# Embedding-table GRU over token sequences with tied-embedding output logits

A Trainium2 kernel in raw Bass, and a series of changes to it. Each change is traced through the code, then its result is given.

The kernel first multiplies every embedding row by the input weights, transposing rows through `x_ps`, splitting them into high and low float32r parts, and storing the products in the DRAM tensor `gate_table`. The recurrence then runs in blocks `g = k * QS + q`: Pool gathers table rows into `gathered`, the tensor engine sums them with the recurrent products in `z_ps`, `r_ps` and `c_ps`, ScalarE applies the gates, and VectorE updates `state` and its two parts. While the first two lanes of the batch run, the transposed embedding is built in `embT_hi` and `embT_lo`; later phases interleave logit matmuls for finished lanes with the remaining recurrence. Every engine has its own program, and only semaphore counts order them: one gather semaphore per slot `q`, running counts such as `s_rec`, `s_scaled` and `s_turned` per block, and `s_out` and `s_last` for reuse of the `logits` buffers.

## The inputs

The reference program's inputs, by name, type and shape:

~~~text
r_input_ids: int32 [2048, 50]
r_input_mask: int32 [2048, 50]
L0_rec_emb_table: float32 [12501, 128]
L0_rec_gru_kernel: float32 [128, 384]
L0_rec_gru_rec_kernel: float32 [128, 384]
L0_rec_gru_bias: float32 [2, 384]
~~~

## The kernel

This version passes the check below.

~~~python
from contextlib import ExitStack
import concourse.bass as bass
from concourse import mybir
F32 = mybir.dt.float32
F32R = mybir.dt.float32r
I32 = mybir.dt.int32
U32 = mybir.dt.uint32
ALU = mybir.AluOpType
ACT = mybir.ActivationFunctionType
AX = mybir.AxisListType
P = 128
LANE = 512
CHUNK = 512
BANK = 512
BIG = 1.0e30
HUGE = 3.0e38
def gru_logits(nc, ids, mask, emb, w_in, w_rec, bias, out):
    B, T = ids.shape
    V, H = emb.shape
    G = 3 * H
    NT = B // P
    LANES = B // LANE
    TPL = LANE // P
    HALF = LANE // 2
    SETS = 2
    QS = 4
    FULL = V // CHUNK
    REST = V - FULL * CHUNK
    TPC = CHUNK // P
    VP = V + V % 2
    SLOTS = 4
    ROUNDS = FULL // SLOTS
    WHOLE = [(j, P) for j in range(TPC)]
    RAGGED = [(j, min(P, REST - j * P)) for j in range((REST + P - 1) // P)]
    BUFFERS = 8
    UPQ = BUFFERS // QS
    lanes = [(lane, 0, LANE) for lane in range(LANES)]
    half_a, half_b = (3, 0, HALF), (3, HALF, HALF)
    FIRST = [lanes[0], lanes[1], lanes[0], lanes[1]]
    SECOND = [lanes[2], half_a, lanes[2], half_b]
    THIRD = [half_a, half_b, half_a, half_b]
    K2 = T // 2
    K3 = 2 * K2
    K4 = K3 + T // 4
    BLOCKS = QS * K4 + 2
    assert H == P and LANES == 4 and T % 4 == 2 and UPQ == 2
    assert K2 == FULL + 1
    assert FULL % SLOTS == 0 and FULL == 2 * (K4 - K3)
    def tiles_of(blk):
        return blk[2] // P
    def phase_of(k):
        return FIRST if k < K2 else SECOND if k < K3 else THIRD
    def gathers(k, q):
        return sum(16 * tiles_of(phase_of(j)[q]) for j in range(k))
    table = nc.dram_tensor("gate_table", [V + 1, G], F32).ap()
    out_v = out.rearrange("(p n) v -> p n v", n=NT)
    with ExitStack() as ctx:
        def sb(name, shape, dt=F32):
            return ctx.enter_context(nc.sbuf_tensor(name, shape, dt))
        def psum(name, shape):
            return ctx.enter_context(nc.psum_tensor(name, shape, F32))
        def sem(name):
            return ctx.enter_context(nc.semaphore(name))
        ident = sb("ident", [P, P], F32R)
        w_in_sb = sb("w_in_sb", [P, G])
        w_in_hi = sb("w_in_hi", [P, G], F32R)
        w_in_lo = sb("w_in_lo", [P, G], F32R)
        w_rec_sb = sb("w_rec_sb", [P, G])
        w_rec_hi = sb("w_rec_hi", [P, G], F32R)
        w_rec_lo = sb("w_rec_lo", [P, G], F32R)
        bias_sb = sb("bias_sb", [P, 2, 3])
        zr_bias = sb("zr_bias", [P, 2])
        warm = sb("warm", [P, SETS])
        nan_row = sb("nan_row", [P, NT])
        index = sb("index", [P, BLOCKS, TPL], U32)
        index_now = sb("index_now", [P, QS, TPL], U32)
        gathered = sb("gathered", [P, QS, TPL, G], F32R)
        state = sb("state", [P, LANES, LANE])
        state_hi = sb("state_hi", [P, LANES, LANE], F32R)
        state_lo = sb("state_lo", [P, LANES, LANE], F32R)
        gates = sb("gates", [P, 3, SETS, LANE])
        kept = sb("kept", [P, SETS, LANE])
        emb_rows = sb("emb_rows", [P, SLOTS, TPC, H])
        embT_hi = sb("embT_hi", [P, VP], F32R)
        embT_lo = sb("embT_lo", [P, VP], F32R)
        logits = sb("logits", [P, BUFFERS, CHUNK])
        length = sb("length", [P, NT])
        last = sb("last", [P, NT])
        wrap = sb("wrap", [P, NT])
        bad = sb("bad", [P, NT])
        z_sb, r_sb, cand = gates[:, 0], gates[:, 1], gates[:, 2]
        table_rows = gates[:].rearrange("p a b c -> p (a b c)").rearrange("p (k n g) -> p k n g", k=2, n=TPC)
        rowsT_hi = state_hi[:, 2:4]
        rowsT_lo = state_lo[:, 2:4]
        freeze_row = state[0:1, 2, 0:G]
        scratch = logits[:].rearrange("p n v -> p (n v)")
        ids_sb = scratch[:, 0:NT * T].bitcast(I32)
        mask_sb = scratch[:, NT * T:2 * NT * T].bitcast(I32)
        row_f = scratch[:, 2 * NT * T:3 * NT * T]
        flag_f = scratch[:, 3 * NT * T:4 * NT * T]
        t_int = scratch[:, 4 * NT * T:(4 * NT + 1) * T].bitcast(I32)
        t_f32 = scratch[:, (4 * NT + 1) * T:(4 * NT + 2) * T]
        z_ps = psum("z_ps", [P, SETS, BANK])
        r_ps = psum("r_ps", [P, SETS, BANK])
        c_ps = psum("c_ps", [P, SETS, BANK])
        x_ps = psum("x_ps", [P, 2, CHUNK])
        s_ids = sem("s_ids")
        s_w_in = sem("s_w_in")
        s_small = sem("s_small")
        s_zeroed = sem("s_zeroed")
        s_ident = sem("s_ident")
        s_iota = sem("s_iota")
        s_bias = sem("s_bias")
        s_w_in_parts = sem("s_w_in_parts")
        s_w_rec_parts = sem("s_w_rec_parts")
        s_math = sem("s_math")
        s_freeze_row = sem("s_freeze_row")
        s_freeze_out = sem("s_freeze_out")
        s_emb = [sem(f"s_emb{s}") for s in range(SLOTS)]
        s_rowsT_ps = sem("s_rowsT_ps")
        s_rowsT_hi = sem("s_rowsT_hi")
        s_rowsT_lo = sem("s_rowsT_lo")
        s_proj = sem("s_proj")
        s_proj_dve = sem("s_proj_dve")
        s_proj_act = sem("s_proj_act")
        s_table = [sem(f"s_table{k}") for k in range(2)]
        s_index = [sem(f"s_index{q}") for q in range(QS)]
        s_go = sem("s_go")
        s_gather = [sem(f"s_gather{q}") for q in range(QS)]
        s_turned = sem("s_turned")
        s_rec = sem("s_rec")
        s_z_in = sem("s_z_in")
        s_r = sem("s_r")
        s_z = sem("s_z")
        s_scaled = sem("s_scaled")
        s_cand = sem("s_cand")
        s_kept = sem("s_kept")
        s_new = sem("s_new")
        s_start = sem("s_start")
        s_state = sem("s_state")
        s_state_hi = sem("s_state_hi")
        s_state_lo = sem("s_state_lo")
        s_rows = sem("s_rows")
        s_rowsT = sem("s_rowsT")
        s_hi = sem("s_hi")
        s_lo = sem("s_lo")
        s_unit = sem("s_unit")
        s_copied = [sem(f"s_copied{b}") for b in range(2)]
        s_out = [sem(f"s_out{q}") for q in range(QS)]
        s_last = [sem(f"s_last{n}") for n in range(BUFFERS)]
        UNITS2 = 2 * TPL * (FULL + 1)
        UNITS3 = 3 * TPL * (FULL + 1)
        PUTS = [K4 - K2 + (q < 2) for q in range(QS)]
        def emb_chunk(chunk):
            return emb[bass.ds(chunk * CHUNK, CHUNK), :].rearrange("(n p) h -> p n h", p=P)
        def ragged_rows(j, m):
            return slice(FULL * CHUNK + j * P, FULL * CHUNK + j * P + m)
        block = ctx.enter_context(nc.Block())
        @block.sync
        def _(sp):
            sp.dma_start(w_in_sb[:], w_in).then_inc(s_w_in, 16)
            for s in range(SLOTS):
                sp.dma_start(emb_rows[:, s], emb_chunk(s)).then_inc(s_emb[s], 16)
            sp.dma_start(ids_sb, ids.rearrange("(p n) t -> p (n t)", n=NT)).then_inc(s_ids, 16)
            sp.dma_start(mask_sb, mask.rearrange("(p n) t -> p (n t)", n=NT)).then_inc(s_ids, 16)
            sp.dma_start(w_rec_sb[:], w_rec).then_inc(s_small, 16)
            with nc.allow_non_contiguous_dma(reason="768 words of bias, once"):
                for k in range(2):
                    sp.dma_start(bias_sb[:, k, :], bias[k].rearrange("(g p) -> p g", p=P)).then_inc(s_small, 16)
            sp.wait_ge(s_freeze_row, 2)
            sp.dma_start(table[V:V + 1, :], freeze_row).then_inc(s_freeze_out, 16)
            def store_rows(chunk, k):
                sp.wait_ge(s_proj_dve, (chunk + 1) * (TPC // 2))
                sp.wait_ge(s_proj_act, (chunk + 1) * (TPC // 2))
                sp.dma_start(table[bass.ds(chunk * CHUNK, CHUNK), :].rearrange("(n p) g -> p n g", p=P),
                             table_rows[:, k]).then_inc(s_table[k], 16)
            with sp.Fori(0, ROUNDS - 1) as i:
                for s in range(SLOTS):
                    sp.wait_ge(s_rowsT_ps, SLOTS * i + s + 1)
                    sp.dma_start(emb_rows[:, s], emb_chunk(SLOTS * i + (SLOTS + s))).then_inc(s_emb[s], 16)
                    store_rows(SLOTS * i + s, s % 2)
            sp.wait_ge(s_rowsT_ps, FULL - SLOTS + 1)
            for j, m in RAGGED:
                sp.dma_start(emb_rows[0:m, 0, j, :], emb[ragged_rows(j, m), :]).then_inc(s_emb[0], 16)
            for s in range(SLOTS):
                store_rows(FULL - SLOTS + s, s % 2)
            sp.wait_ge(s_proj_dve, FULL * (TPC // 2) + 1)
            sp.wait_ge(s_proj_act, FULL * (TPC // 2) + 1)
            for j, m in RAGGED:
                sp.dma_start(table[ragged_rows(j, m), :], table_rows[0:m, 0, j, :]).then_inc(s_table[0], 16)
            def place_index(k, q, blk, done):
                if done is not None:
                    sp.wait_ge(s_gather[q], done)
                n = tiles_of(blk)
                sp.dma_start(index_now[:, q, 0:n],
                             index[:, bass.ds(QS * k + q, 1), 0:n].rearrange("p a n -> p (a n)")).then_inc(s_index[q], 16)
            def place_next(k0, k, q):
                blk = phase_of(k0)[q]
                place_index(k + 1, q, blk, (k - (k0 - 1)) * (16 * tiles_of(blk)) + gathers(k0, q))
            def put(k, q, n, v0, width):
                for j in range(UPQ):
                    sp.wait_ge(s_copied[j], (k - K2) * QS + q + 1)
                sp.dma_start(out_v[:, n:n + UPQ, bass.ds(v0, width)],
                             logits[:, q * UPQ:(q + 1) * UPQ, 0:width]).then_inc(s_out[q], 16)
            sp.wait_ge(s_math, MATH_STEPS)
            for q in range(QS):
                place_index(0, q, FIRST[q], None)
            sp.wait_ge(s_rowsT_ps, FULL + 1)
            for j, m in RAGGED:
                sp.dma_start(emb_rows[0:m, 0, j, :], emb[ragged_rows(j, m), :]).then_inc(s_rows, 16)
            for q in range(QS):
                place_next(0, 0, q)
            with sp.Fori(1, K2 - 1) as k:
                sp.wait_ge(s_rowsT, k)
                sp.dma_start(emb_rows[:, 0], emb_chunk(k - 1)).then_inc(s_rows, 16)
                for q in range(QS):
                    place_next(0, k, q)
            sp.wait_ge(s_rowsT, K2 - 1)
            sp.dma_start(emb_rows[:, 0], emb_chunk(K2 - 2)).then_inc(s_rows, 16)
            for q in range(QS):
                place_index(K2, q, SECOND[q], gathers(K2, q))
            for q in range(QS):
                place_next(K2, K2, q)
                put(K2, q, q * UPQ, FULL * CHUNK, REST)
            with sp.Fori(1, K3 - K2 - 1) as i:
                for q in range(QS):
                    place_next(K2, i + K2, q)
                    put(i + K2, q, q * UPQ, (i - 1) * CHUNK, CHUNK)
            for q in range(QS):
                place_index(K3, q, THIRD[q], gathers(K3, q))
                put(K3 - 1, q, q * UPQ, (K3 - K2 - 2) * CHUNK, CHUNK)
            with sp.Fori(0, K4 - K3 - 1) as i:
                for q in range(QS):
                    place_next(K3, i + K3, q)
                    put(i + K3, q, 2 * TPL + (q % 2) * UPQ, (2 * i + q // 2) * CHUNK, CHUNK)
            for q in range(QS):
                if q < 2:
                    place_next(K3, K4 - 1, q)
                put(K4 - 1, q, 2 * TPL + (q % 2) * UPQ, (FULL - 2 + q // 2) * CHUNK, CHUNK)
            for q in range(2):
                put(K4, q, 2 * TPL + q * UPQ, FULL * CHUNK, REST)
            def put_last(i, u, v0, width):
                n = (u + UNITS3) % BUFFERS
                tile = 3 * TPL + u % TPL
                sp.wait_ge(s_copied[u % 2], i * (BUFFERS // 2) + (UNITS3 + u) // 2 + 1)
                sp.dma_start(out_v[:, tile:tile + 1, bass.ds(v0, width)], logits[:, n:n + 1, 0:width]).then_inc(s_last[n], 16)
            with sp.Fori(0, FULL // 2) as i:
                for u in range(BUFFERS):
                    put_last(i, u, (2 * i + u // TPL) * CHUNK, CHUNK)
            for u in range(TPL):
                put_last(FULL // 2, u, FULL * CHUNK, REST)
            for q in range(QS):
                sp.wait_ge(s_out[q], 16 * PUTS[q])
            for n in range(BUFFERS):
                more = (n - UNITS3) % BUFFERS < TPL
                sp.wait_ge(s_last[n], 16 * (FULL // 2 + more))
        @block.gpsimd
        def _(pool):
            nc.gpsimd.memset(ident[:].bitcast(F32), 0.0).then_inc(s_zeroed, 1)
            nc.gpsimd.iota(t_int, pattern=[[1, T]], base=0, channel_multiplier=0).then_inc(s_iota, 1)
            pool.wait_ge(s_zeroed, 1)
            nc.gpsimd.affine_select(out=ident[:], in_=ident[:].bitcast(F32), compare_op=ALU.not_equal, fill=1.0, base=0,
                                    pattern=[[-1, P]], channel_multiplier=1).then_inc(s_ident, 1)
            if VP > V:
                nc.gpsimd.memset(embT_hi[:, V:VP].bitcast(F32), 0.0)
                nc.gpsimd.memset(embT_lo[:, V:VP].bitcast(F32), 0.0)
            for lane in range(2):
                nc.gpsimd.memset(state[:, lane], 0.0)
                nc.gpsimd.memset(state_hi[:, lane].bitcast(F32), 0.0)
                nc.gpsimd.memset(state_lo[:, lane].bitcast(F32), 0.0).then_inc(s_start, 1)
            pool.wait_ge(s_table[0], 16 * (FULL // 2 + len(RAGGED)))
            pool.wait_ge(s_table[1], 16 * (FULL // 2))
            pool.wait_ge(s_freeze_out, 16)
            def gather(k, q, blk, first=False):
                if not first:
                    pool.wait_ge(s_turned, (k - 1) * QS + q + 1)
                pool.wait_ge(s_index[q], 16 * (k + 1))
                pool.sem_inc(s_go, 1)
                for n in range(tiles_of(blk)):
                    nc.gpsimd.indirect_dma_start(
                        gathered[:, q, n, :].bitcast(F32), None, table,
                        bass.IndirectOffsetOnAxis(ap=index_now[:, q, n:n + 1], axis=0)).then_inc(s_gather[q], 16)
            for q in range(QS):
                gather(0, q, FIRST[q], first=True)
            with pool.Fori(1, K2) as k:
                for q in range(QS):
                    gather(k, q, FIRST[q])
            with pool.Fori(K2, K3) as k:
                for q in range(QS):
                    gather(k, q, SECOND[q])
            with pool.Fori(K3, K4) as k:
                for q in range(QS):
                    gather(k, q, THIRD[q])
            for q in range(2):
                gather(K4, q, THIRD[q])
        @block.tensor
        def _(pe):
            pe.wait_ge(s_ident, 1)
            def turn_rows(bank, slot, tiles):
                for j, m in tiles:
                    turned = nc.tensor.transpose(x_ps[:, bank, j * P:j * P + m], emb_rows[0:m, slot, j, :],
                                                 ident[0:m, 0:m].bitcast(F32))
                return turned
            def transpose_rows(c, s, landed, tiles=WHOLE, first=False):
                pe.wait_ge(s_emb[s], 16 * landed)
                if not first:
                    pe.wait_ge(s_rowsT_lo, c - 1)
                turn_rows(s % 2, s, tiles).then_inc(s_rowsT_ps, 1)
            def project(c, k, tiles=WHOLE, first=False):
                pe.wait_ge(s_rowsT_lo, c + 1)
                for j, m in tiles:
                    if not first:
                        pe.wait_ge((s_proj_dve, s_proj_act)[j % 2], c * (TPC // 2) + j // 2 - 1)
                    bank = (z_ps, r_ps)[j // 2][0:m, j % 2, 0:G]
                    high = rowsT_hi[:, k, j * P:j * P + m]
                    low = rowsT_lo[:, k, j * P:j * P + m]
                    nc.tensor.matmul(bank, high, w_in_hi[:], start=True, stop=False)
                    nc.tensor.matmul(bank, high, w_in_lo[:], start=False, stop=False)
                    nc.tensor.matmul(bank, low, w_in_hi[:], start=False, stop=True).then_inc(s_proj, 1)
            transpose_rows(0, 0, 1, first=True)
            transpose_rows(1, 1, 1, first=True)
            pe.wait_ge(s_w_in_parts, 2)
            project(0, 0, first=True)
            for s in range(1, SLOTS):
                transpose_rows(s + 1, (s + 1) % SLOTS, 1 + (s + 1) // SLOTS)
                project(s, s % 2)
            with pe.Fori(1, ROUNDS - 1) as i:
                for s in range(SLOTS):
                    transpose_rows(SLOTS * i + (s + 1), (s + 1) % SLOTS, i + (1 + (s + 1) // SLOTS))
                    project(SLOTS * i + s, s % 2)
            for s in range(SLOTS - 1):
                transpose_rows(FULL - SLOTS + s + 1, s + 1, ROUNDS)
                project(FULL - SLOTS + s, s % 2)
            transpose_rows(FULL, 0, ROUNDS + len(RAGGED), tiles=RAGGED)
            project(FULL - 1, 1)
            project(FULL, 0, tiles=RAGGED)
            pe.wait_ge(s_w_rec_parts, 2)
            pe.wait_ge(s_proj_dve, FULL * (TPC // 2) + 1)
            pe.wait_ge(s_proj_act, FULL * (TPC // 2) + 1)
            def add_rows(bank, blk, q, gate, first):
                for n in range(tiles_of(blk)):
                    turned = nc.tensor.matmul(bank[:, n * P:(n + 1) * P].bitcast(F32R), gathered[:, q, n, gate * H:(gate + 1) * H],
                                              ident[:], is_transpose=True, start=(first and n == 0), stop=True,
                                              skip_group_check=True)
                return turned
            def add_high(bank, high, gate, first):
                cols = slice(gate * H, (gate + 1) * H)
                nc.tensor.matmul(bank, w_rec_hi[:, cols], high, start=first, stop=True, skip_group_check=True)
                return nc.tensor.matmul(bank, w_rec_lo[:, cols], high, start=False, stop=True, skip_group_check=True)
            def add_low(bank, low, gate):
                return nc.tensor.matmul(bank, w_rec_hi[:, gate * H:(gate + 1) * H], low, start=False, stop=True,
                                        skip_group_check=True)
            def finish(g, q, blk):
                pe.wait_ge(s_scaled, g + 1)
                add_rows(c_ps[:, q % SETS, 0:blk[2]], blk, q, 2, False).then_inc(s_turned, 1)
            def step(k, q, blk, behind, done, meanwhile=(), start=False, started=None):
                g = k * QS + q
                lane, c0, width = blk
                high = state_hi[:, lane, c0:c0 + width]
                low = state_lo[:, lane, c0:c0 + width]
                z_bank, r_bank, c_bank = (t[:, q % SETS, 0:width] for t in (z_ps, r_ps, c_ps))
                pe.wait_ge(s_z, g + 1)
                if started is not None:
                    pe.wait_ge(s_start, started)
                if not start:
                    pe.wait_ge(s_state_hi, g + 1 - SETS)
                add_high(r_bank, high, 1, True)
                add_high(c_bank, high, 2, True)
                if behind is not None:
                    finish(g - 1, (q - 1) % QS, behind)
                pe.wait_ge(s_gather[q], done)
                add_rows(r_bank, blk, q, 1, False)
                if not start:
                    pe.wait_ge(s_state_lo, g + 1 - SETS)
                add_low(r_bank, low, 1).then_inc(s_rec, 1)
                add_low(c_bank, low, 2).then_inc(s_rec, 1)
                add_rows(z_bank, blk, q, 0, True)
                add_high(z_bank, high, 0, False)
                add_low(z_bank, low, 0).then_inc(s_z_in, 1)
                for work in meanwhile:
                    work()
            def landed(k0, k, q):
                return (k - (k0 - 1)) * (16 * tiles_of(phase_of(k0)[q])) + gathers(k0, q)
            def vocabulary(n, copied, tiles):
                def work():
                    pe.wait_ge(s_rows, n)
                    if copied is not None:
                        pe.wait_ge(s_lo, copied)
                    turn_rows(0, 0, tiles).then_inc(s_rowsT, 1)
                return work
            def unit(tile, copies, parity, v0, width, bank):
                if copies is None:
                    pe.wait_ge(s_lo, FULL + 1)
                else:
                    pe.wait_ge(s_copied[parity], copies)
                even = width + width % 2
                lane, n = tile // TPL, tile % TPL
                high = state_hi[:, lane, n * P:(n + 1) * P]
                low = state_lo[:, lane, n * P:(n + 1) * P]
                nc.tensor.matmul(bank[:, 0:even], high, embT_hi[:, bass.ds(v0, even)], start=True, stop=False)
                nc.tensor.matmul(bank[:, 0:even], high, embT_lo[:, bass.ds(v0, even)], start=False, stop=False)
                nc.tensor.matmul(bank[:, 0:even], low, embT_hi[:, bass.ds(v0, even)],
                                 start=False, stop=True).then_inc(s_unit, 1)
            def units(k, q, tile, v0, width, first=False):
                def work():
                    for j in range(UPQ):
                        unit(tile + j, None if first else (k - K2) * QS + q, j, v0, width, x_ps[:, j])
                return [work]
            for q in range(QS):
                step(0, q, FIRST[q], FIRST[q - 1] if q else None, landed(0, 0, q), [vocabulary(16 * len(RAGGED), None, RAGGED)] if q == 0 else (),
                     start=(q < SETS), started=2)
            with pe.Fori(1, K2) as k:
                for q in range(QS):
                    step(k, q, FIRST[q], FIRST[q - 1], landed(0, k, q),
                         [vocabulary(16 * k + 16 * len(RAGGED), k, WHOLE)] if q == 0 else ())
            for q in range(QS):
                step(K2, q, SECOND[q], SECOND[q - 1] if q else FIRST[QS - 1], landed(K2, K2, q),
                     units(K2, q, q * UPQ, FULL * CHUNK, REST, first=(q == 0)), started=4)
            with pe.Fori(1, K3 - K2) as i:
                for q in range(QS):
                    step(i + K2, q, SECOND[q], SECOND[q - 1], landed(K2, i + K2, q),
                         units(i + K2, q, q * UPQ, (i - 1) * CHUNK, CHUNK))
            with pe.Fori(0, K4 - K3) as i:
                for q in range(QS):
                    step(i + K3, q, THIRD[q], THIRD[q - 1], landed(K3, i + K3, q),
                         units(i + K3, q, 2 * TPL + (q % 2) * UPQ, (2 * i + q // 2) * CHUNK, CHUNK))
            for q in range(2):
                step(K4, q, THIRD[q], THIRD[q - 1], landed(K3, K4, q), units(K4, q, 2 * TPL + q * UPQ, FULL * CHUNK, REST))
            finish(BLOCKS - 1, 1, THIRD[1])
            def last_units(i, v0, count, width, first=False):
                for u in range(count):
                    if first and u == 0:
                        pe.wait_ge(s_state_lo, BLOCKS - 1)
                    if first and u == 2:
                        pe.wait_ge(s_state_lo, BLOCKS)
                    back = 0 if first and u < 2 else 1
                    unit(3 * TPL + u % TPL, i * (BUFFERS // 2) + (UNITS3 // 2 + u // 2 - back), u % 2,
                         v0 + u // TPL * CHUNK, width, (x_ps, z_ps)[u % 4 // 2][:, u % 2])
            last_units(0, 0, BUFFERS, CHUNK, first=True)
            with pe.Fori(1, FULL // 2) as i:
                last_units(i, 2 * i * CHUNK, BUFFERS, CHUNK)
            last_units(FULL // 2, FULL * CHUNK, TPL, REST)
        def last_unit(i, u):
            tile = 3 * TPL + u % TPL
            return ((x_ps, z_ps)[u % 4 // 2][:, u % 2], (u + UNITS3) % BUFFERS, nan_row[:, tile:tile + 1])
        @block.scalar
        def _(act):
            def table_high(c, k, first=False):
                act.wait_ge(s_rowsT_ps, c + 1)
                if not first:
                    act.wait_ge(s_proj, (c - 1) * TPC)
                nc.scalar.copy(rowsT_hi[:, k], x_ps[:, k]).then_inc(s_rowsT_hi, 1)
            def table_tiles(c, k, stored, tiles=TPC, width=CHUNK):
                for j in range(1, tiles, 2):
                    act.wait_ge(s_proj, c * TPC + j + 1)
                    if stored is not None and j == 1:
                        act.wait_ge(s_table[k], 16 * stored)
                    m = min(P, width - j * P)
                    nc.scalar.copy(table_rows[0:m, k, j, :], (z_ps, r_ps)[j // 2][0:m, 1, 0:G]).then_inc(s_proj_act, 1)
            table_high(0, 0, first=True)
            table_high(1, 1, first=True)
            table_tiles(0, 0, None)
            table_high(2, 0)
            table_tiles(1, 1, None)
            with act.Fori(1, FULL // 2) as i:
                table_high(2 * i + 1, 1)
                table_tiles(2 * i, 0, i)
                table_high(2 * i + 2, 0)
                table_tiles(2 * i + 1, 1, i)
            table_tiles(FULL, 0, FULL // 2, tiles=len(RAGGED), width=REST)
            act.wait_ge(s_bias, 1)
            for b in range(SETS):
                nc.scalar.activation(warm[:, b:b + 1], zr_bias[:, b:b + 1], ACT.Sigmoid).then_inc(s_z, 1)
            def gate(k, q, blk, meanwhile=None):
                g = k * QS + q
                b, width = q % SETS, blk[2]
                act.wait_ge(s_rec, 2 * g + 1)
                nc.scalar.activation(r_sb[:, b, 0:width], r_ps[:, b, 0:width], ACT.Sigmoid, bias=zr_bias[:, 1:2]).then_inc(s_r, 1)
                act.wait_ge(s_z_in, g + 1)
                nc.scalar.activation(z_sb[:, b, 0:width], z_ps[:, b, 0:width], ACT.Sigmoid, bias=zr_bias[:, 0:1]).then_inc(s_z, 1)
                if meanwhile is not None:
                    meanwhile()
                act.wait_ge(s_turned, g + 1)
                nc.scalar.activation(cand[:, b, 0:width], c_ps[:, b, 0:width], ACT.Tanh, bias=bias_sb[:, 0, 2:3]).then_inc(s_cand, 1)
            def high_part(n, v0, width):
                def work():
                    act.wait_ge(s_rowsT, n)
                    nc.scalar.copy(embT_hi[:, bass.ds(v0, width)], x_ps[:, 0, 0:width]).then_inc(s_hi, 1)
                return work
            def copy_units(k, q, tile, width, first=False):
                def work():
                    for j in range(UPQ):
                        act.wait_ge(s_unit, (k - K2) * (QS * UPQ) + q * UPQ + j + 1)
                        if not first:
                            act.wait_ge(s_out[q], 16 * (k - K2))
                        nc.scalar.activation(logits[:, q * UPQ + j, 0:width], x_ps[:, j, 0:width], ACT.Identity,
                                             bias=nan_row[:, tile + j:tile + j + 1]).then_inc(s_copied[j], 1)
                return work
            for q in range(QS):
                gate(0, q, FIRST[q], high_part(1, FULL * CHUNK, REST) if q == 0 else None)
            with act.Fori(1, K2) as k:
                for q in range(QS):
                    gate(k, q, FIRST[q], high_part(k + 1, (k - 1) * CHUNK, CHUNK) if q == 0 else None)
            for q in range(QS):
                gate(K2, q, SECOND[q], copy_units(K2, q, q * UPQ, REST, first=True))
            with act.Fori(K2 + 1, K3) as k:
                for q in range(QS):
                    gate(k, q, SECOND[q], copy_units(k, q, q * UPQ, CHUNK))
            with act.Fori(K3, K4) as k:
                for q in range(QS):
                    gate(k, q, THIRD[q], copy_units(k, q, 2 * TPL + (q % 2) * UPQ, CHUNK))
            for q in range(2):
                gate(K4, q, THIRD[q], copy_units(K4, q, 2 * TPL + q * UPQ, REST))
            def copy_last(i, u, width, first=False):
                bank, n, nan = last_unit(i, u)
                act.wait_ge(s_unit, i * BUFFERS + (UNITS3 + u + 1))
                if first:
                    act.wait_ge(s_out[n // UPQ], 16 * PUTS[n // UPQ])
                else:
                    act.wait_ge(s_last[n], 16 * i)
                nc.scalar.activation(logits[:, n, 0:width], bank[:, 0:width], ACT.Identity, bias=nan).then_inc(s_copied[0], 1)
            for u in range(0, BUFFERS, 2):
                copy_last(0, u, CHUNK, first=True)
            with act.Fori(1, FULL // 2) as i:
                for u in range(0, BUFFERS, 2):
                    copy_last(i, u, CHUNK)
            for u in range(0, TPL, 2):
                copy_last(FULL // 2, u, REST)
        @block.vector
        def _(dve):
            nc.vector.memset(freeze_row[:, 0:H], BIG).then_inc(s_freeze_row, 1)
            nc.vector.memset(freeze_row[:, H:G], 0.0).then_inc(s_freeze_row, 1)
            def split(high, low, whole, s_parts):
                nc.vector.tensor_copy(high, whole).then_inc(s_parts, 1)
                dve.wait_ge(s_parts, 1)
                nc.vector.tensor_tensor(low, whole, high.bitcast(F32), ALU.subtract).then_inc(s_parts, 1)
            dve.wait_ge(s_w_in, 16)
            split(w_in_hi[:], w_in_lo[:], w_in_sb[:], s_w_in_parts)
            def table_low(c, k):
                dve.wait_ge(s_rowsT_hi, c + 1)
                nc.vector.tensor_tensor(rowsT_lo[:, k], x_ps[:, k], rowsT_hi[:, k].bitcast(F32), ALU.subtract).then_inc(s_rowsT_lo, 1)
            def table_tiles(c, k, stored, tiles=TPC, width=CHUNK):
                for j in range(0, tiles, 2):
                    dve.wait_ge(s_proj, c * TPC + j + 1)
                    if stored is not None and j == 0:
                        dve.wait_ge(s_table[k], 16 * stored)
                    m = min(P, width - j * P)
                    nc.vector.tensor_copy(table_rows[0:m, k, j, :], (z_ps, r_ps)[j // 2][0:m, 0, 0:G]).then_inc(s_proj_dve, 1)
            table_low(0, 0)
            table_low(1, 1)
            table_tiles(0, 0, None)
            table_low(2, 0)
            table_tiles(1, 1, None)
            dve.wait_ge(s_small, 16 * 3)
            nc.vector.tensor_tensor(zr_bias[:], bias_sb[:, 0, 0:2], bias_sb[:, 1, 0:2], ALU.add).then_inc(s_bias, 1)
            split(w_rec_hi[:], w_rec_lo[:], w_rec_sb[:], s_w_rec_parts)
            def indices():
                steps = [0]
                def chained(ins):
                    steps[0] += 1
                    ins.then_inc(s_math, 1)
                    dve.wait_ge(s_math, steps[0])
                dve.wait_ge(s_ids, 32)
                dve.wait_ge(s_iota, 1)
                chained(nc.vector.tensor_reduce(length[:], mask_sb.rearrange("p (n t) -> p n t", t=T), AX.X, ALU.add))
                chained(nc.vector.tensor_scalar(length[:], length[:], -1.0, None, ALU.add))
                chained(nc.vector.tensor_scalar(wrap[:], length[:], 0.0, float(T), ALU.is_lt, ALU.mult))
                chained(nc.vector.tensor_tensor(last[:], length[:], wrap[:], ALU.add))
                chained(nc.vector.tensor_scalar(bad[:], last[:], 0.0, None, ALU.is_lt))
                chained(nc.vector.tensor_scalar(wrap[:], last[:], float(T - 1), None, ALU.is_gt))
                chained(nc.vector.tensor_tensor(bad[:], bad[:], wrap[:], ALU.add))
                chained(nc.vector.tensor_scalar(bad[:], bad[:], HUGE, HUGE, ALU.mult, ALU.mult))
                chained(nc.vector.tensor_tensor(nan_row[:], bad[:], bad[:], ALU.subtract))
                chained(nc.vector.tensor_copy(row_f, ids_sb))
                chained(nc.vector.tensor_scalar(flag_f, row_f, 0.0, float(V), ALU.is_lt, ALU.mult))
                chained(nc.vector.tensor_tensor(row_f, row_f, flag_f, ALU.add))
                chained(nc.vector.tensor_scalar(row_f, row_f, 0.0, float(V - 1), ALU.max, ALU.min))
                chained(nc.vector.tensor_copy(t_f32, t_int))
                chained(nc.vector.tensor_tensor(flag_f.rearrange("p (n t) -> p n t", t=T),
                                        t_f32.rearrange("p (a t) -> p a t", a=1).to_broadcast([P, NT, T]),
                                        last[:].rearrange("p (n a) -> p n a", a=1).to_broadcast([P, NT, T]), ALU.is_gt))
                def place(rows, n0, n1, t0, t1):
                    flags, numbers = (x.rearrange("p (n t) -> p n t", t=T)[:, n0:n1, t0:t1] for x in (flag_f, row_f))
                    chained(nc.vector.scalar_tensor_tensor(out=rows, in0=flags, scalar=float(V), in1=numbers,
                                                   op0=ALU.mult, op1=ALU.max))
                for lane in range(3):
                    blocks = index[:, 0:QS * K2] if lane < 2 else index[:, QS * K2:QS * K3]
                    place(blocks.rearrange("p (t b) n -> p b n t", b=2)[:, lane % 2], lane * TPL, (lane + 1) * TPL, 0, T)
                second = index[:, QS * K2:QS * K3].rearrange("p (t b) n -> p b n t", b=4)
                third = index[:, QS * K3:BLOCKS].rearrange("p (t b) n -> p b n t", b=2)
                for half in range(2):
                    n0 = 3 * TPL + half * (TPL // 2)
                    n1 = n0 + TPL // 2
                    place(second[:, 2 * half + 1, 0:TPL // 2], n0, n1, 0, K3 - K2)
                    place(third[:, half, 0:TPL // 2], n0, n1, K3 - K2, T)
                assert steps[0] == MATH_STEPS
            indices()
            with dve.Fori(1, FULL // 2) as i:
                table_low(2 * i + 1, 1)
                table_tiles(2 * i, 0, i)
                table_low(2 * i + 2, 0)
                table_tiles(2 * i + 1, 1, i)
            table_tiles(FULL, 0, FULL // 2, tiles=len(RAGGED), width=REST)
            def low_state(g, blk):
                lane, c0, width = blk
                cols = slice(c0, c0 + width)
                dve.wait_ge(s_state_hi, g + 1)
                nc.vector.tensor_tensor(state_lo[:, lane, cols], state[:, lane, cols], state_hi[:, lane, cols].bitcast(F32),
                                        ALU.subtract).then_inc(s_state_lo, 1)
            def update(k, q, blk, behind, meanwhile=None):
                g = k * QS + q
                b = q % SETS
                lane, c0, width = blk
                h = state[:, lane, c0:c0 + width]
                z, r, new, kept_b, c_bank = (t[:, b, 0:width] for t in (z_sb, r_sb, cand, kept, c_ps))
                dve.wait_ge(s_rec, 2 * g + 2)
                dve.wait_ge(s_r, g + 1)
                nc.vector.scalar_tensor_tensor(out=c_bank, in0=c_bank, scalar=bias_sb[:, 1, 2:3], in1=r,
                                               op0=ALU.add, op1=ALU.mult).then_inc(s_scaled, 1)
                if behind is not None:
                    low_state(g - 1, behind)
                dve.wait_ge(s_z, g + 1 + SETS)
                nc.vector.tensor_tensor(kept_b, z, h, ALU.mult).then_inc(s_kept, 1)
                if meanwhile is not None:
                    meanwhile()
                dve.wait_ge(s_cand, g + 1)
                nc.vector.scalar_tensor_tensor(out=new, in0=z, scalar=-1.0, in1=new, op0=ALU.add, op1=ALU.mult).then_inc(s_new, 1)
                dve.wait_ge(s_kept, g + 1)
                dve.wait_ge(s_new, g + 1)
                nc.vector.tensor_tensor(h, kept_b, new, ALU.subtract).then_inc(s_state, 1)
                dve.wait_ge(s_state, g + 1)
                nc.vector.tensor_copy(state_hi[:, lane, c0:c0 + width], h).then_inc(s_state_hi, 1)
            def low_part(n, v0, width):
                def work():
                    dve.wait_ge(s_hi, n)
                    nc.vector.tensor_tensor(embT_lo[:, bass.ds(v0, width)], x_ps[:, 0, 0:width],
                                            embT_hi[:, bass.ds(v0, width)].bitcast(F32), ALU.subtract).then_inc(s_lo, 1)
                return work
            for q in range(QS):
                update(0, q, FIRST[q], FIRST[q - 1] if q else None, low_part(1, FULL * CHUNK, REST) if q == 0 else None)
            for lane in range(2, 4):
                nc.vector.memset(state[:, lane], 0.0)
                nc.vector.memset(state_hi[:, lane].bitcast(F32), 0.0)
                nc.vector.memset(state_lo[:, lane].bitcast(F32), 0.0).then_inc(s_start, 1)
            with dve.Fori(1, K2) as k:
                for q in range(QS):
                    update(k, q, FIRST[q], FIRST[q - 1], low_part(k + 1, (k - 1) * CHUNK, CHUNK) if q == 0 else None)
            for q in range(QS):
                update(K2, q, SECOND[q], SECOND[q - 1] if q else FIRST[QS - 1])
            with dve.Fori(K2 + 1, K3) as k:
                for q in range(QS):
                    update(k, q, SECOND[q], SECOND[q - 1])
            with dve.Fori(K3, K4) as k:
                for q in range(QS):
                    update(k, q, THIRD[q], THIRD[q - 1])
            for q in range(2):
                update(K4, q, THIRD[q], THIRD[q - 1])
            low_state(BLOCKS - 1, THIRD[1])
            def copy_last(i, u, width, first=False):
                bank, n, nan = last_unit(i, u)
                dve.wait_ge(s_unit, i * BUFFERS + (UNITS3 + u + 1))
                if first:
                    dve.wait_ge(s_out[n // UPQ], 16 * PUTS[n // UPQ])
                else:
                    dve.wait_ge(s_last[n], 16 * i)
                nc.vector.tensor_scalar(logits[:, n, 0:width], bank[:, 0:width], nan, None, ALU.add).then_inc(s_copied[1], 1)
            for u in range(1, BUFFERS, 2):
                copy_last(0, u, CHUNK, first=True)
            with dve.Fori(1, FULL // 2) as i:
                for u in range(1, BUFFERS, 2):
                    copy_last(i, u, CHUNK)
            for u in range(1, TPL, 2):
                copy_last(FULL // 2, u, REST)
MATH_STEPS = 15 + 3 + 4
_INS = ['r_input_ids', 'r_input_mask', 'L0_rec_emb_table', 'L0_rec_gru_kernel', 'L0_rec_gru_rec_kernel',
        'L0_rec_gru_bias']
def kernel(**inputs):
    import numpy as _np
    import concourse.bacc as _bacc
    from concourse import mybir as _mybir
    from concourse.bass_utils import run_bass_kernel_spmd as _run
    nc = _bacc.Bacc("TRN2", target_bir_lowering=False, num_devices=1)
    arrays, args = {}, []
    for name in _INS:
        a = _np.ascontiguousarray(inputs[name])
        arrays[f"in_{name}_dram"] = a
        args.append(nc.dram_tensor(f"in_{name}_dram", a.shape, _mybir.dt.from_np(a.dtype), kind="ExternalInput").ap())
    shape = (inputs['r_input_ids'].shape[0], inputs['L0_rec_emb_table'].shape[0])
    args.append(nc.dram_tensor("out_0_dram", shape, F32, kind="ExternalOutput").ap())
    gru_logits(nc, *args)
    r = _run(nc, [arrays], core_ids=[0])
    return r.results[0]["out_0_dram"]
~~~

## The check

Each version is built for the chip and then run in the instruction-level simulator with its race detector on. The run must end, and the outputs must be finite and agree with the reference within bounds. A version can fail by a data race (a PSUM bank conflict among them), a semaphore race, a deadlock, NaN or inf, wrong values, a read of memory that it has not written, or a refusal by the build. The simulator fills memory that was never written with NaN and refuses most reads of bytes that still belong to an earlier tile.

## Change 1, to the kernel above

~~~diff
--- before.py
+++ after.py
@@ -335,8 +335,6 @@
             project(FULL - 1, 1)
             project(FULL, 0, tiles=RAGGED)
             pe.wait_ge(s_w_rec_parts, 2)
-            pe.wait_ge(s_proj_dve, FULL * (TPC // 2) + 1)
-            pe.wait_ge(s_proj_act, FULL * (TPC // 2) + 1)
             def add_rows(bank, blk, q, gate, first):
                 for n in range(tiles_of(blk)):
                     turned = nc.tensor.matmul(bank[:, n * P:(n + 1) * P].bitcast(F32R), gathered[:, q, n, gate * H:(gate + 1) * H],
~~~

The change deletes the tensor engine's waits on `s_proj_dve` and `s_proj_act` between the table projection and the recurrence. Two things are to be checked: whether every vector copy out of `z_ps` and `r_ps` in `table_tiles` is ordered before the first `step` matmul that writes the same bank, and whether the scalar copies out of those banks are ordered before it too.

In `table_tiles` the vector engine copies tile 0 from `z_ps[:, 0]` and tile 2 from `r_ps[:, 0]`, two increments of `s_proj_dve` per full chunk. Tile 2 of chunk `FULL - 1` is increment `2 * FULL`. The tensor engine's last wait on that count is in `project(FULL, 0, tiles=RAGGED)` at j = 0, for `2 * FULL - 1`. Its `s_rowsT_lo` wait is met by `table_low`, which VectorE issues before the copies of chunk `FULL - 1`.

`step(0, 0, ...)` then awaits `s_z` at 1, from a ScalarE warm-up, and `s_start` at 2, from Pool. `add_high(r_bank, high, 1, True)` writes 512 columns of `r_ps[:, 0]`, ahead of the `s_gather` wait. Read and write share a bank and all quadrants unordered; the Trainium skill's page "PSUM — Partial Sum Buffer" calls that a collision error.

ScalarE reads set 1. Its first overwrite is in `step(0, 1, ...)`, behind block 0's `s_gather` wait; that gather follows the ragged stores, issued after `s_proj_act` reaches `2 * FULL + 1`. Those copies are ordered; the tile 2 copy is not.

Verdict: it fails with a data race.

Result: the version failed with a data race.

~~~text
PsumBankConflict: PSUM bank conflict (core 0): PE WRITE(r_ps) and the earlier DVE READ(r_ps) both use PSUM bank 2, partitions 0-31, and nothing orders them: the earlier instruction is DVE instruction #102 and engine PE is only synchronized with DVE instructions through #101. Two engines may not access one 2048-byte PSUM bank within the same 32-partition quadrant at the same time, reads included and whether or not their bytes overlap (here partitions 0-127 on DVE and 0-127 on PE): the bank is one single-ported RAM per partition and the hardware does not arbitrate. On trn2 the NEFF runs to completion and NRT reports TRAINIUM_NC_ERROR_TYPE_PSUM_COLLISION (NRT_EXEC_COMPLETED_WITH_ERR, code 1004), a colliding read can return corrupted data and a colliding Activation or DVE write is mostly dropped; measured for every pairing of a PE write, an Activation read or write and a DVE read or write in one block, clean across quadrants and across banks. Order the two with a semaphore wait, or put them on different banks. (neuron-cc's scheduler fences such pairs, in a pass concourse does not run; Tile serializes the accesses to each PSUM bank.)
[cut]
~~~

## Change 2, to the kernel above

~~~diff
--- before.py
+++ after.py
@@ -364,12 +364,8 @@
                     pe.wait_ge(s_start, started)
                 if not start:
                     pe.wait_ge(s_state_hi, g + 1 - SETS)
-                add_high(r_bank, high, 1, True)
+                add_high(r_bank, high, 1, False)
                 add_high(c_bank, high, 2, True)
-                if behind is not None:
-                    finish(g - 1, (q - 1) % QS, behind)
-                pe.wait_ge(s_gather[q], done)
-                add_rows(r_bank, blk, q, 1, False)
                 if not start:
                     pe.wait_ge(s_state_lo, g + 1 - SETS)
                 add_low(r_bank, low, 1).then_inc(s_rec, 1)
~~~

The change removes from `step` the call to `finish`, the wait on `s_gather` and the `add_rows` into `r_bank`, and makes the first `add_high` into `r_bank` accumulate. Two things are to be checked: whether `s_turned` reaches every count that `gate` and `gather` wait for, and whether `r_bank` starts each block cleared and receives the gathered reset-gate rows.

`gate` for block 0 waits for `s_turned` at 1, and `gather(1, 0, ...)` does too. The only remaining post is the closing `finish(BLOCKS - 1, 1, THIRD[1])`, behind all steps. `step(0, 2, ...)` needs `s_state_hi` at 1, VectorE needs `s_cand` at 1, and ScalarE needs that `s_turned`: a closed circle.

`r_bank` in block 0 holds a projection tile in columns 0 to 383 with its written-bits set, so `add_high` adds to it; the other columns, cleared by the projection's `start=True`, are overwritten. The reset gate is finite, but wrong and without its gathered rows.

The removed wait also guarded `add_rows(z_bank, blk, q, 0, True)`, which transposes `gathered[:, 0]`. That gather stands behind the ragged table stores, so a store and then the gather must land one after the other, at about 2 µs fixed cost each (the Trainium skill, "DMA: Bandwidth & Descriptors"); past the projection waits, PE awaits only `s_z`, from a warm-up activation, and `s_start`, from Pool's early memsets, and issues six matmuls. It reads unwritten bytes, NaN, and four 128-column tiles fill `z_ps[:, 0]`. In `step(0, 0, ...)` the `add_high(z_bank, high, 0, False)` that follows adds onto that NaN with no wait on `s_turned` ahead of it, so NaN is met before the circle closes.

Verdict: it produces NaN or inf.

Result: the version produced NaN or inf.

~~~text
NonfiniteError: unnamed has 65536 nan elements, 100%
~~~

## Change 3, to the kernel above

~~~diff
--- before.py
+++ after.py
@@ -46,6 +46,9 @@
     assert H == P and LANES == 4 and T % 4 == 2 and UPQ == 2
     assert K2 == FULL + 1
     assert FULL % SLOTS == 0 and FULL == 2 * (K4 - K3)
+    UNITS = (((0,), (1, 2, 3), (4,), (5, 6, 7)), ((0, 1), (2, 3), (4, 5), (6, 7)))
+    def lane2_tile(q):
+        return 2 * TPL - (q // 2) * TPL
     def tiles_of(blk):
         return blk[2] // P
     def phase_of(k):
@@ -335,8 +338,6 @@
             project(FULL - 1, 1)
             project(FULL, 0, tiles=RAGGED)
             pe.wait_ge(s_w_rec_parts, 2)
-            pe.wait_ge(s_proj_dve, FULL * (TPC // 2) + 1)
-            pe.wait_ge(s_proj_act, FULL * (TPC // 2) + 1)
             def add_rows(bank, blk, q, gate, first):
                 for n in range(tiles_of(blk)):
                     turned = nc.tensor.matmul(bank[:, n * P:(n + 1) * P].bitcast(F32R), gathered[:, q, n, gate * H:(gate + 1) * H],
@@ -350,26 +351,21 @@
             def add_low(bank, low, gate):
                 return nc.tensor.matmul(bank, w_rec_hi[:, gate * H:(gate + 1) * H], low, start=False, stop=True,
                                         skip_group_check=True)
-            def finish(g, q, blk):
-                pe.wait_ge(s_scaled, g + 1)
-                add_rows(c_ps[:, q % SETS, 0:blk[2]], blk, q, 2, False).then_inc(s_turned, 1)
-            def step(k, q, blk, behind, done, meanwhile=(), start=False, started=None):
+            def step(k, q, blk, done, meanwhile=(), start=False, started=None):
                 g = k * QS + q
                 lane, c0, width = blk
                 high = state_hi[:, lane, c0:c0 + width]
                 low = state_lo[:, lane, c0:c0 + width]
                 z_bank, r_bank, c_bank = (t[:, q % SETS, 0:width] for t in (z_ps, r_ps, c_ps))
+                pe.wait_ge(s_gather[q], done)
                 pe.wait_ge(s_z, g + 1)
+                add_rows(r_bank, blk, q, 1, True)
                 if started is not None:
                     pe.wait_ge(s_start, started)
                 if not start:
                     pe.wait_ge(s_state_hi, g + 1 - SETS)
-                add_high(r_bank, high, 1, True)
+                add_high(r_bank, high, 1, False)
                 add_high(c_bank, high, 2, True)
-                if behind is not None:
-                    finish(g - 1, (q - 1) % QS, behind)
-                pe.wait_ge(s_gather[q], done)
-                add_rows(r_bank, blk, q, 1, False)
                 if not start:
                     pe.wait_ge(s_state_lo, g + 1 - SETS)
                 add_low(r_bank, low, 1).then_inc(s_rec, 1)
@@ -379,6 +375,8 @@
                 add_low(z_bank, low, 0).then_inc(s_z_in, 1)
                 for work in meanwhile:
                     work()
+                pe.wait_ge(s_scaled, g + 1)
+                add_rows(c_bank, blk, q, 2, False).then_inc(s_turned, 1)
             def landed(k0, k, q):
                 return (k - (k0 - 1)) * (16 * tiles_of(phase_of(k0)[q])) + gathers(k0, q)
             def vocabulary(n, copied, tiles):
@@ -407,26 +405,24 @@
                         unit(tile + j, None if first else (k - K2) * QS + q, j, v0, width, x_ps[:, j])
                 return [work]
             for q in range(QS):
-                step(0, q, FIRST[q], FIRST[q - 1] if q else None, landed(0, 0, q), [vocabulary(16 * len(RAGGED), None, RAGGED)] if q == 0 else (),
+                step(0, q, FIRST[q], landed(0, 0, q), [vocabulary(16 * len(RAGGED), None, RAGGED)] if q == 0 else (),
                      start=(q < SETS), started=2)
             with pe.Fori(1, K2) as k:
                 for q in range(QS):
-                    step(k, q, FIRST[q], FIRST[q - 1], landed(0, k, q),
+                    step(k, q, FIRST[q], landed(0, k, q),
                          [vocabulary(16 * k + 16 * len(RAGGED), k, WHOLE)] if q == 0 else ())
             for q in range(QS):
-                step(K2, q, SECOND[q], SECOND[q - 1] if q else FIRST[QS - 1], landed(K2, K2, q),
-                     units(K2, q, q * UPQ, FULL * CHUNK, REST, first=(q == 0)), started=4)
+                step(K2, q, SECOND[q], landed(K2, K2, q), units(K2, q, q * UPQ, FULL * CHUNK, REST, first=(q == 0)),
+                     started=4)
             with pe.Fori(1, K3 - K2) as i:
                 for q in range(QS):
-                    step(i + K2, q, SECOND[q], SECOND[q - 1], landed(K2, i + K2, q),
-                         units(i + K2, q, q * UPQ, (i - 1) * CHUNK, CHUNK))
+                    step(i + K2, q, SECOND[q], landed(K2, i + K2, q), units(i + K2, q, q * UPQ, (i - 1) * CHUNK, CHUNK))
             with pe.Fori(0, K4 - K3) as i:
                 for q in range(QS):
-                    step(i + K3, q, THIRD[q], THIRD[q - 1], landed(K3, i + K3, q),
+                    step(i + K3, q, THIRD[q], landed(K3, i + K3, q),
                          units(i + K3, q, 2 * TPL + (q % 2) * UPQ, (2 * i + q // 2) * CHUNK, CHUNK))
             for q in range(2):
-                step(K4, q, THIRD[q], THIRD[q - 1], landed(K3, K4, q), units(K4, q, 2 * TPL + q * UPQ, FULL * CHUNK, REST))
-            finish(BLOCKS - 1, 1, THIRD[1])
+                step(K4, q, THIRD[q], landed(K3, K4, q), units(K4, q, 2 * TPL + q * UPQ, FULL * CHUNK, REST))
             def last_units(i, v0, count, width, first=False):
                 for u in range(count):
                     if first and u == 0:
~~~

The change makes `step` wait for its gather and add its `r_bank` rows first, finish its own candidate rows last, and drops two projection waits; two unused names appear. Two things are to be checked: whether the last `table_tiles` copies from `z_ps` and `r_ps` precede the first `step` writes there, and whether the closing `s_scaled` wait needs nothing the tensor engine issues later.

`step(0, 0, ...)` now begins with `pe.wait_ge(s_gather[q], done)`, where `landed(0, 0, 0)` is 64, four tiles of 16. Pool issues that gather only after `s_table[0]` reaches `16 * (FULL // 2 + len(RAGGED))`, which includes the ragged stores. The sync engine issues those stores after `s_proj_dve` and `s_proj_act` each reach `FULL * (TPC // 2) + 1`: two copies per full chunk and one ragged copy on each engine. Every copy out of `z_ps` and `r_ps` is therefore complete before `add_rows(r_bank, blk, q, 1, True)`, the first write, whose `start` at n = 0 clears the bank's written-bits.

The closing wait wants `s_scaled` at `g + 1`. VectorE posts it after `s_rec` at `2 * g + 2` and `s_r` at `g + 1`; both `add_low` increments stand earlier in the same step. VectorE reaches that instruction after update `g - 1`, which needs `s_cand` at `g`, hence `s_turned` at `g`, posted at the end of step `g - 1`. The `meanwhile` work that ScalarE may await is also issued before the wait. Nothing later is needed.

Verdict: it passes the check.

Result: the version passed the check.

## Change 4, on top of change 3

~~~diff
--- before.py
+++ after.py
@@ -46,9 +46,6 @@
     assert H == P and LANES == 4 and T % 4 == 2 and UPQ == 2
     assert K2 == FULL + 1
     assert FULL % SLOTS == 0 and FULL == 2 * (K4 - K3)
-    UNITS = (((0,), (1, 2, 3), (4,), (5, 6, 7)), ((0, 1), (2, 3), (4, 5), (6, 7)))
-    def lane2_tile(q):
-        return 2 * TPL - (q // 2) * TPL
     def tiles_of(blk):
         return blk[2] // P
     def phase_of(k):
@@ -222,16 +219,22 @@
             sp.dma_start(emb_rows[:, 0], emb_chunk(K2 - 2)).then_inc(s_rows, 16)
             for q in range(QS):
                 place_index(K2, q, SECOND[q], gathers(K2, q))
-            for q in range(QS):
-                place_next(K2, K2, q)
-                put(K2, q, q * UPQ, FULL * CHUNK, REST)
+            for p in (0, 2):
+                for q in (p, p + 1):
+                    place_next(K2, K2, q)
+                for q in (p, p + 1):
+                    put(K2, q, q * UPQ, FULL * CHUNK, REST)
             with sp.Fori(1, K3 - K2 - 1) as i:
-                for q in range(QS):
-                    place_next(K2, i + K2, q)
-                    put(i + K2, q, q * UPQ, (i - 1) * CHUNK, CHUNK)
-            for q in range(QS):
-                place_index(K3, q, THIRD[q], gathers(K3, q))
-                put(K3 - 1, q, q * UPQ, (K3 - K2 - 2) * CHUNK, CHUNK)
+                for p in (0, 2):
+                    for q in (p, p + 1):
+                        place_next(K2, i + K2, q)
+                    for q in (p, p + 1):
+                        put(i + K2, q, q * UPQ, (i - 1) * CHUNK, CHUNK)
+            for p in (0, 2):
+                for q in (p, p + 1):
+                    place_index(K3, q, THIRD[q], gathers(K3, q))
+                for q in (p, p + 1):
+                    put(K3 - 1, q, q * UPQ, (K3 - K2 - 2) * CHUNK, CHUNK)
             with sp.Fori(0, K4 - K3 - 1) as i:
                 for q in range(QS):
                     place_next(K3, i + K3, q)
@@ -338,6 +341,8 @@
             project(FULL - 1, 1)
             project(FULL, 0, tiles=RAGGED)
             pe.wait_ge(s_w_rec_parts, 2)
+            pe.wait_ge(s_proj_dve, FULL * (TPC // 2) + 1)
+            pe.wait_ge(s_proj_act, FULL * (TPC // 2) + 1)
             def add_rows(bank, blk, q, gate, first):
                 for n in range(tiles_of(blk)):
                     turned = nc.tensor.matmul(bank[:, n * P:(n + 1) * P].bitcast(F32R), gathered[:, q, n, gate * H:(gate + 1) * H],
~~~

The change issues second-phase index placements in pairs ahead of the matching pair of `put` calls, restores the `s_proj_dve` and `s_proj_act` waits, and removes two unused names. Two things are to be checked: whether the `s_gather` count awaited for a pair's second member is reachable before the first member's `put`, and whether `s_index` and `s_out` keep the per-`q` order `gather` and `copy_units` count on.

`place_next(K2, k, p + 1)` waits for the gather of block `(k, p + 1)`; for `p` = 0 and `k` = `K2` the count is `64 * K2 + 32`, since `SECOND[1]` has two tiles. `gather(k, q, ...)` needs `s_index[q]` at `16 * (k + 1)`, placed one iteration earlier, and `s_turned` at `(k - 1) * QS + q + 1`, from step `(k - 1, q)`. That step can involve copies of iteration `k - 1`, which await `s_out` at `16 * (k - 1 - K2)`: puts up to iteration `k - 2`, already issued. `put(k, p, ...)` is first needed by `copy_units` at `k + 1`. The second member's wait is reachable.

For each `q` there is still one placement and one put per `k`, in rising `k`, so `s_index[q]` and `s_out[q]` step by 16 as before the pairing. `put` still waits for both `s_copied` counts at `(k - K2) * QS + q + 1`, so it reads filled buffers. The restored waits ask `FULL * (TPC // 2) + 1`, the counts that the sync engine already awaits, and those copies need nothing that the tensor engine issues after the waits.

Verdict: it passes the check.

Result: the version passed the check.
